# A change to a kernel

A Trainium2 kernel in raw Bass. Each change is traced through the code before it is run; then its result is given, and at the end why.

## The inputs

From the reference program:

~~~python
kernel_name = 'mk_pixart_resid_d1_seqx_r4_3ef942'
~~~

The reference program's inputs, by name, type and shape:

~~~text
x: float32 [8, 512, 256]
ctx_1024: float32 [8, 64, 256]
condB_tau: float32 [8]
fside_BxS2_0: float32 [8, 64]
L0_xcond_Wq: float32 [256, 256]
L0_xcond_bq: float32 [256]
L0_xcond_Wk: float32 [256, 256]
L0_xcond_bk: float32 [256]
L0_xcond_Wv: float32 [256, 256]
L0_xcond_bv: float32 [256]
L0_xcond_Wo: float32 [256, 256]
L0_xcond_bo: float32 [256]
L0_ffn_ln1_w: float32 [256]
L0_ffn_ln2_w: float32 [256]
L0_ffn_Wq: float32 [256, 256]
L0_ffn_bq: float32 [256]
L0_ffn_Wk: float32 [256, 64]
L0_ffn_bk: float32 [64]
L0_ffn_Wv: float32 [256, 64]
L0_ffn_bv: float32 [64]
L0_ffn_qn_w: float32 [16]
L0_ffn_kn_w: float32 [16]
L0_ffn_Wg: float32 [16, 16]
L0_ffn_bg: float32 [16]
L0_ffn_Wo: float32 [256, 256]
L0_ffn_bo: float32 [256]
L0_ffn_Wr: float32 [256, 8]
L0_ffn_br: float32 [8]
L0_ffn_W1: float32 [8, 256, 1024]
L0_ffn_b1: float32 [8, 1024]
L0_ffn_W2: float32 [8, 512, 256]
L0_ffn_b2: float32 [8, 256]
~~~

## The kernel

This version passes the check below. Parts that the changes do not touch are left out, as marked.

~~~python
from contextlib import ExitStack
import numpy as np
import concourse.bass as bass
from concourse import mybir
F32 = mybir.dt.float32
F32R = mybir.dt.float32r
BF16 = mybir.dt.bfloat16
I32 = mybir.dt.int32
U32 = mybir.dt.uint32
ALU = mybir.AluOpType
ACT = mybir.ActivationFunctionType
X = mybir.AxisListType.X
P = 128
B, L, D = 8, 512, 256
S = 64
H, E = 16, 16
KV = 4
HS = H + KV
QKV = (H + 2 * KV) * E
NE, HID = 8, 512
C = D // P
T = L // P
TT = B * T
N = B * L
NT = TT + NE - 1
PAIRS = H // 2
# ... lines 27 to 37 left out
CONST, CONST_N = columns([
    ("ident", P), ("causal", P), ("before", P), ("ones", P), ("same_head", P), ("row", P),
# ... lines 40 to 42 left out
PAR, PAR_N = columns([
    ("c_bo", D), ("bqkv", QKV), ("f_bo", D), ("ln2", D), ("qkn", KV * E), ("qn", KV * E), ("br", NE), ("c_bv", D),
    ("tau", B), ("c_bq", C), ("c_bk", C), ("bg", 1), ("ln1", C), ("Wg", P),
])
WGT, WGT_N = columns([("c_q", D), ("c_o", D), ("qkv", QKV), ("f_o", D), ("r", NE)])
CTX, CTX_N = columns([("c_k", D), ("c_v", D), ("ctx", B * S)])
class Steps:
    def __init__(self, sem, names):
        self.sem, self.names = sem, list(names)
        self.n = len(self.names)
        self.index = {name: i for i, name in enumerate(self.names)}
        assert len(self.index) == self.n
    def value(self, b, name):
        return b * self.n + (self.index[name] + 1)
def wait(eng, steps, b, name):
    v = steps.value(b, name)
    if isinstance(v, int) and v <= 0:
        return
    eng.wait_ge(steps.sem, v)
POINTS = 3 * PAIRS
AT = {"cs0": 0, "cs1": 1, "cT0": 2, "cs2": 3, "co0": 3, "cT1": 4, "cs3": 5, "co1": 5,
      "cT2": 6, "co2": 7, "cT3": 7, "co3": 8, "wo": 10, "ln2": 11, "y": 11, "h": 12, "hT": 13, "qkv0": 14, "qkv1": 15,
      "rope": 16, "norm": 17, "split": 18, "twice": 19, "st0": 21, "st1": 23}
# ... lines 66 to 71 stand in the diff
TILES4 = range(T)
ST0, ST1 = ["stk0", "stq0", "stq1", "stq2", "stq3"], ["stk1", "stq4", "stq5", "stq6", "stq7"]
ST_ACT = ST0[0::2] + ST1[1::2]
NEWTON = [f"{op}{k}" for k in range(3) for op in ("newton_a", "newton_b", "newton_c")]
FRONT_PE = in_order(AT, [(f"co{t}", [f"co{t}"]) for t in TILES4]
                    + [(f"cT{t}", [f"cT{t}0", f"cT{t}1"]) for t in TILES4]
                    + [(f"cs{t}", [f"cs{t}0", f"cs{t}1"]) for t in TILES4]
                    + [("wo", ["wo0", "wo1"]), ("hT", ["hT0", "hT1"]), ("qkv0", ["qkv0", "qkv1"]), ("qkv1", ["qkv2", "qkv3"]),
# ... lines 80 to 91 left out
HEAD_PE, HEAD_ACT = ["xT0", "xT1", "cq0", "cq1"], ["xT0", "xT1"]
HEAD_DVE = ["ln1_stats", "ln1_aggr", "xn", "cq0", "cq1"]
HEAD_POOL = ["ln1_eps", "ln1_rstd", "kbd", "vbd", "xbo"]
# ... lines 95 to 115 left out
SCORE_BANKS = 2
SCORE_BANK = {name: i % SCORE_BANKS for i, name in enumerate(UNITS)}
def before_in_ring(units, bank, name):
    same = [n for n in units if bank[n] == bank[name]]
# ... lines 120 to 128 left out
def build(nc, ins, out):
    with ExitStack() as ctx:
        def sb(name, shape, dt=F32):
            return ctx.enter_context(nc.sbuf_tensor(name, shape, dt))
        def sem(name):
            return ctx.enter_context(nc.semaphore(name))
        banks = ctx.enter_context(nc.psum_tensor("banks", [P, 8, L], F32))
        ps_s, ps_v, ps_f, ps_b = banks[:, 0:2], banks[:, 2:4], banks[:, 4:7], banks[:, 7]
        ps_up = banks[:, 0:4].rearrange("p (d half) n -> p d (half n)", d=2)
        const = sb("const", [P, CONST_N])
# ... lines 139 to 144 left out
        ln_eps, rms_eps = sb("ln_eps", [P, T]), sb("rms_eps", [P, T])
        sq = sb("sq", [P, PAIRS, L], F32R)
        sk = sb("sk", [P, 2, L], F32R)
        WEX = C * 2 * HID + HID // P * D
# ... lines 149 to 162 left out
        kT = take(C, B * S)
        kbd = take(C, PAIRS, S)
        v_all = take(B, D)
        vbd = take(PAIRS, 2 * E)
        x_in = take(T, D)
        xn = take(T, D)
# ... lines 169 to 172 left out
        cs = take(2, H * S)
# ... lines 174 to 180 left out
        par = take(PAR_N)
        wgt = take(C, WGT_N)
        x1 = take(2, T, D)
        y = take(2, T, D)
        qkv = take(T, QKV)
# ... lines 186 to 190 left out
        h2 = take(T, D)
        h2T = gate
        stats = take(3, T, 6)
        mv = take(3, T, 2)
        tiny = take(12, T)
# ... lines 196 to 202 left out
        assert used[0] <= ARENA, used[0]
        ctxw = arena[:, pt_at:pt_at + C * CTX_N].rearrange("p (c n) -> p c n", c=C)
        delta_r = arena[0:3, stack_at:stack_at + B * S]
        delta_s = arena[0:3, stack_at + B * S:stack_at + 2 * B * S]
        delta_parts = arena[0:3, stack_at + 2 * B * S:stack_at + 4 * B * S].bitcast(BF16).rearrange("p (k n) -> p k n", k=4)
        delta3 = sb("delta3", [3, B * S], BF16)
        ones3 = sb("ones3", [3, P], BF16)
        carrier = sb("carrier", [1, 2])
        def wait_apart(eng, steps, b, name):
            wait(eng, steps, b, name)
            if eng is nc.gpsimd:
# ... lines 214 to 216 left out
        def cst(name, rows=P):
            a, n = CONST[name]
            return const[0:rows, a:a + n]
        def prm(name, rows=P):
            a, n = PAR[name]
            return par[0:rows, a:a + n]
        def w(name):
            a, n = WGT[name]
            return wgt[:, :, a:a + n]
        def cx(name):
            a, n = CTX[name]
            return ctxw[:, :, a:a + n]
# ... lines 229 to 236 stand in the diff
        f_dve, f_pool = Steps(sem("front_dve"), FRONT_DVE), Steps(sem("front_pool"), FRONT_POOL)
        a_pe, a_act = Steps(sem("scores_pe"), UNITS), Steps(sem("probs_act"), UNITS)
        a_pool, v_pe = Steps(sem("masked_pool"), MASKS), Steps(sem("attended_pe"), ATTENDED)
        v_dve, n_dve = Steps(sem("values_dve"), ["v"]), Steps(sem("attention_dve"), ["rec0", "n0", "rec1", "n1"])
        b_pe, b_act = Steps(sem("back_pe"), BACK_PE), Steps(sem("back_act"), BACK_ACT)
# ... lines 242 to 248 stand in the diff
            if n in HEAD_PE:
                front_reader[n] = (h_act, n) if n in HEAD_ACT else (h_dve, n)
            elif n in FRONT_ACT:
                front_reader[n] = (f_act, n)
            elif n[:2] == "cs":
                front_reader[n] = (f_dve, "csub" + n[2:])
            elif n[:2] == "wo":
# ... lines 256 to 285 left out
        b2 = take2(NE, D)
        hot_at = at[0]
        res = take2(4, D)
        got = take2(2, 2 * D)
# ... lines 290 to 293 left out
        yo = take2(2, D)
        small = [take2(TT, NE) for _ in range(9)]
        rsmall = take2(12, TT + NE)
        assert at[0] <= ARENA, at[0]
# ... lines 298 to 305 left out
        g_pe, u_pe, t_pe, y_pe = (Steps(sem(name), ["done"]) for name in ("rows_T_pe", "up_pe", "hidden_T_pe", "down_pe"))
        g_act, sig_act, t_act = (Steps(sem(name), ["done"]) for name in ("rows_T_act", "sigmoid_act", "hidden_T_act"))
        ub_dve, hid_dve = (Steps(sem(name), ["done"]) for name in ("up_bias_dve", "hidden_dve"))
        yb_dve, out_dve = (Steps(sem(name), ["done"]) for name in ("down_bias_dve", "output_dve"))
        in_pool, out_pool = (Steps(sem(name), ["done"]) for name in ("rows_in_pool", "rows_out_pool"))
# ... lines 311 to 313 left out
        def expert_weights(sp, e):
            sp.dma_start(wex[:, e, 0:C * 2 * HID].rearrange("p (c n) -> p c n", c=C),
                         ins["W1"][e].rearrange("(c p) n -> p c n", p=P)).then_inc(w_ready[e], 16)
            sp.dma_start(wex[:, e, C * 2 * HID:WEX].rearrange("p (c n) -> p c n", c=HID // P),
                         ins["W2"][e].rearrange("(c p) n -> p c n", p=P)).then_inc(w_ready[e], 16)
        def early_loads(sp):
            for steps in (f_pe, f_act, f_dve, f_pool, h_pe, h_act, h_dve, h_pool):
                sp.wait_ge(steps.sem, B * steps.n)
            for e in range(EARLY):
                expert_weights(sp, e)
        def moe_loads(sp):
            sp.wait_ge(b_dve.sem, B * b_dve.n)
            sp.wait_ge(rows_stored, 32 * B)
            for e in range(NE):
                if e >= EARLY:
                    expert_weights(sp, e)
                sp.dma_start(b1[:, e, :], ins["b1"][e:e + 1, :].to_broadcast([P, 2 * HID])).then_inc(w_ready[e], 16)
                sp.dma_start(b2[:, e, :], ins["b2"][e:e + 1, :].to_broadcast([P, D])).then_inc(w_ready[e], 16)
        def pe_routing(pe):
            pe.wait_ge(r_dve, R_HOT)
            hot = small[2].rearrange("p t e -> p (t e)")
            nc.tensor.matmul(ps_f[:, 0, 0:TT * NE], cst("before"), hot, start=True, stop=True)
            nc.tensor.matmul(ps_f[:, 1, 0:TT * NE], cst("ones"), hot, start=True, stop=True).then_inc(r_pe, 1)
# ... lines 337 to 343 left out
        def dve_routing(dve):
            count = [0]
            def done(inst):
                count[0] += 1
                inst.then_inc(r_dve, 1)
                dve.wait_ge(r_dve, count[0])
            def over_e(v):
                return v.unsqueeze(2).to_broadcast([P, TT, NE])
            v = nc.vector
            tt = v.tensor_tensor
            wait(dve, b_dve, B - 1, "lg")
            dve.wait_ge(rows_stored, 32 * B)
            mx, rank = rsmall[:, 0, 0:TT], cst("rank")
# ... lines 357 to 359 left out
            done(tt(score, eq, rank.unsqueeze(1).to_broadcast([P, TT, NE]), ALU.mult))
            done(v.tensor_reduce(mx, score, X, ALU.max))
            done(tt(hot, score, over_e(mx), ALU.is_equal))
            assert count[0] == R_HOT
# ... lines 364 to 366 left out
            done(v.tensor_copy(tot, ps_f[:, 1, 0:TT * NE].rearrange("p (t e) -> p e t", e=NE)))
            cur, k = tot, 1
            for nxt in (et[1], et[2], et[1], et[2], et[1]):
                v.tensor_copy(nxt[:, :, 0:k], cur[:, :, 0:k])
                done(tt(nxt[:, :, k:], cur[:, :, k:], cur[:, :, 0:TT - k], ALU.add))
# ... lines 372 to 375 left out
            done(tt(et[3], run[:, :, TT - 1:TT].to_broadcast([P, NE, TT]), cst("tile_limit").unsqueeze(1).to_broadcast([P, NE, TT]), ALU.is_gt))
            tiles, first, first_row = rsmall[:, 1, 0:NE], rsmall[:, 2, 0:NE], rsmall[:, 3, 0:NE]
            done(v.tensor_reduce(tiles, et[3], X, ALU.add))
            square = small[7].rearrange("p t e -> p (t e)")[:, 0:NE * NE].rearrange("p (a b) -> p a b", a=NE)
            done(tt(square, tiles.unsqueeze(1).to_broadcast([P, NE, NE]), cst("earlier").rearrange("p (a b) -> p a b", a=NE), ALU.mult))
            done(v.tensor_reduce(first, square, X, ALU.add))
            done(v.tensor_scalar(first_row, first, float(P), None, ALU.mult))
            base = et[3]
            done(tt(base, before, first_row.unsqueeze(2).to_broadcast([P, NE, TT]), ALU.add))
            row_te = small[8]
            done(tt(row_te, ps_f[:, 0, 0:TT * NE].rearrange("p (t e) -> p t e", e=NE), base.rearrange("p e t -> p t e"), ALU.add))
            done(tt(row_te, row_te, hot, ALU.mult))
            row = rsmall[:, 4, 0:TT]
            done(v.tensor_reduce(row, row_te, X, ALU.add))
# ... lines 390 to 396 left out
            done(tt(tile_hot[:, :, 0, :], cst("tile_no").unsqueeze(1).to_broadcast([P, TT, NT + 1]),
                    tile_f.unsqueeze(2).to_broadcast([P, TT, NT + 1]), ALU.is_equal))
            done(v.tensor_scalar(tile_hot[:, :, 1, :], tile_hot[:, :, 0, :], cst("token")[:, 0:1], None, ALU.mult))
            done(tt(tile_hot[:, :, 2, :], tile_hot[:, :, 0, :], cst("tile_no")[:, 0:TT].unsqueeze(2).to_broadcast([P, TT, NT + 1]), ALU.mult))
            assert count[0] == R_TILE_HOT, count[0]
            for t in range(0, TT, HOT_CHUNK):
                done(tt(row_hot[:, t:t + HOT_CHUNK, :], cst("row").unsqueeze(1).to_broadcast([P, HOT_CHUNK, P]),
                        in_tile_f[:, t:t + HOT_CHUNK].unsqueeze(2).to_broadcast([P, HOT_CHUNK, P]), ALU.is_equal))
# ... lines 405 to 407 left out
            done(tt(cmp, cst("tile_no").unsqueeze(2).to_broadcast([P, nt1, NE]), first.unsqueeze(1).to_broadcast([P, nt1, NE]), ALU.is_ge))
            done(v.tensor_reduce(te, cmp, X, ALU.add))
            done(v.tensor_scalar(tile_expert[:], te, -1.0, None, ALU.add))
            dve.wait_ge(r_pe, 2)
            pad = rsmall[:, 11, 0:nt1]
            done(v.tensor_scalar(pad, ps_v[:, 0, 0:nt1], -float(OUT_OF_RANGE), float(OUT_OF_RANGE), ALU.mult, ALU.add))
            token = rsmall[:, 10, 0:nt1]
            done(v.tensor_scalar(token, ps_v[:, 0, 2 * nt1:3 * nt1], float(P), None, ALU.mult))
            done(tt(routed[:, 0, :], token, ps_v[:, 0, nt1:2 * nt1], ALU.add))
            done(tt(routed[:, 1, :], routed[:, 0, :], pad, ALU.add))
            assert count[0] == R_DONE, count[0]
        def tiles(eng, first, step, last):
# ... lines 420 to 423 left out
            with eng.Fori(2, loops) as k:
# ... lines 425 to 429 left out
        def done(eng, steps, j):
            wait(eng, steps, j, "done")
        def no_tile(j):
            return isinstance(j, int) and not 0 <= j < NT
        def expert(eng, j):
            return eng.value_load(tile_expert[0:1, bass.ds(j, 1)], min_val=0, max_val=NE - 1)
        def dma_done(eng, sems, k, d):
            n = 2 * k + d // 2 + 1
            if not (isinstance(n, int) and n <= 0):
                eng.wait_ge(sems[d % 2], n * 16)
        def rows_there(eng, k, d):
            dma_done(eng, rows_got, k, d)
        def stored(eng, k, d):
            dma_done(eng, out_stored, k, d)
        def y_bank(d):
            return ps_f[:, 2, 0:D] if d % 2 else ps_b[:, 0:D]
        def pe_moe(pe):
            pe.wait_ge(r_dve, R_DONE)
            def rows_T(j, k, d):
# ... lines 449 to 452 left out
                for c in range(C):
                    last = nc.tensor.transpose(ps_f[:, 0, c * P:(c + 1) * P], got[:, d % 2, c * P:(c + 1) * P], ident)
# ... lines 455 to 470 left out
            def hidden_T(j, d):
                done(pe, hid_dve, j)
                done(pe, t_act, j - 1)
                for c in range(HID // P):
                    last = nc.tensor.transpose(ps_f[:, 1, c * P:(c + 1) * P], sg[:, d % 2, c * P:(c + 1) * P], ident)
                last.then_inc(t_pe.sem, 1)
            def down(j, d):
# ... lines 478 to 482 left out
                for c in range(HID // P):
                    a = C * 2 * HID + c * D
                    last = nc.tensor.matmul(y_bank(d), actT[:, d % 2, c * P:(c + 1) * P],
                                            wex[:, bass.ds(e, 1), a:a + D].rearrange("p x n -> p (x n)"),
# ... lines 487 to 498 left out
        def act_moe(act):
            act.wait_ge(r_dve, R_DONE)
            def rows_T(j, d):
# ... lines 502 to 505 left out
                nc.scalar.activation(gT[:, d % 2, :, :].rearrange("p c n -> p (c n)"), ps_f[:, 0, 0:C * P], ACT.Copy).then_inc(g_act.sem, 1)
            def residual(j, k, d):
# ... lines 508 to 511 left out
                nc.scalar.activation(res[:, d % 4, :], got[:, d % 2, D:2 * D], ACT.Copy).then_inc(res_act.sem, 1)
            def hidden_T(j, d):
                done(act, t_pe, j)
                done(act, y_pe, j - 2)
                nc.scalar.activation(actT[:, d % 2, :], ps_f[:, 1, :], ACT.Copy).then_inc(t_act.sem, 1)
# ... lines 517 to 534 left out
        def dve_moe(dve):
            def hidden(j, d):
# ... lines 537 to 542 left out
                nc.vector.tensor_tensor(ub[:, d % 2, :], ps_up[:, d % 2, :], b1[:, bass.ds(e, 1), :].rearrange("p x n -> p (x n)"), ALU.add).then_inc(ub_dve.sem, 1)
                done(dve, sig_act, j)
                nc.vector.tensor_tensor(sg[:, d % 2, :], ub[:, d % 2, 0:HID], sg[:, d % 2, :], ALU.mult).then_inc(hid_dve.sem, 1)
            def output(j, k, d):
# ... lines 547 to 551 left out
                nc.vector.tensor_tensor(yo[:, d % 2, :], y_bank(d), b2[:, bass.ds(e, 1), :].rearrange("p x n -> p (x n)"), ALU.add).then_inc(yb_dve.sem, 1)
                done(dve, res_act, j)
                done(dve, yb_dve, j)
                nc.vector.tensor_tensor(yo[:, d % 2, :], yo[:, d % 2, :], res[:, d % 4, :], ALU.add).then_inc(out_dve.sem, 1)
# ... lines 556 to 593 left out
        def bank_free(eng, unit, b, head=True):
            prev, ago = before_in_bank(unit, head)
            st, name = front_reader[prev]
            wait(eng, st, b - ago, name)
        def fb(unit):
            return ps_f[:, FRONT_BANK[unit], :]
        def pe_transposes(unit, b, blocks, steps):
            for i, blk in enumerate(blocks):
# ... lines 602 to 608 stand in the diff
                                            start=(c == 0), stop=(c == C - 1))
            last.then_inc(su_pe, 1)
# ... lines 611 to 617 stand in the diff
                                                start=(c == 0), stop=(c == C - 1))
                last.then_inc(su_pe, 1)
        def pe_head(pe, p, b):
            if p == HEAD_AT["xT"]:
                wait(pe, h_dve, b, "xn")
                for c in range(C):
                    bank_free(pe, f"xT{c}", b)
                    pe_transposes(f"xT{c}", b, [xn[:, t, c * P:(c + 1) * P] for t in range(T)], h_pe)
            if p == HEAD_AT["cq"]:
                wait(pe, h_act, b, "xT1")
                for g in range(C):
                    bank_free(pe, f"cq{g}", b)
                    for c in range(C):
                        last = nc.tensor.matmul(fb(f"cq{g}"), w("c_q")[:, c, g * P:(g + 1) * P], xnT[:, c, :],
                                                start=(c == 0), stop=(c == C - 1))
                    last.then_inc(h_pe.sem, 1)
        def pe_front(pe, p, b, head):
            def at(stage):
                return p == AT[stage]
            def scores(t):
                if t == 0:
                    wait(pe, h_dve, b, "cq1")
                    wait(pe, h_pool, b, "kbd")
                for g in range(C):
                    bank_free(pe, f"cs{t}{g}", b)
                    nc.tensor.matmul(fb(f"cs{t}{g}"), cqT[:, g, t * P:(t + 1) * P], kbd[:, g, :, :].rearrange("p h s -> p (h s)"),
                                     start=True, stop=False)
                    nc.tensor.matmul(fb(f"cs{t}{g}").rearrange("p (h s) -> p h s", h=PAIRS), ones3[:],
                                     delta3[:, bass.ds(b * S, S)].unsqueeze(1).to_broadcast([3, PAIRS, S]),
# ... lines 647 to 652 left out
            def attended(t):
                wait(pe, f_act, b, f"cT{t}1")
                wait(pe, h_pool, b, "vbd")
                bank_free(pe, f"co{t}", b)
                for kind in range(2):
                    for j in range(PAIRS):
                        stationary = cst("pair_ones") if kind else vbd[:, j, :]
# ... lines 660 to 672 left out
            if at("wo"):
                wait(pe, f_dve, b, "co3")
                for k in range(2):
                    bank_free(pe, f"wo{k}", b)
                    for i in range(2):
                        t = 2 * k + i
                        for c in range(C):
                            last = nc.tensor.matmul(fb(f"wo{k}")[:, i * D:(i + 1) * D], coT[:, c, t * P:(t + 1) * P], w("c_o")[:, c, :],
# ... lines 681 to 687 left out
            for k in range(2):
                if at(f"qkv{k}"):
                    wait(pe, f_act, b, "hT1")
                    for t in (2 * k, 2 * k + 1):
                        bank_free(pe, f"qkv{t}", b)
                        for c in range(C):
                            last = nc.tensor.matmul(fb(f"qkv{t}")[:, 0:QKV], xnT[:, c, t * P:(t + 1) * P], w("qkv")[:, c, :],
# ... lines 695 to 703 left out
        def pe_scores(pe, b, s, u):
# ... lines 705 to 712 left out
            m, bank = s // 4, SCORE_BANK[f"s{s}{u}"]
            for x, kb, a, width in UNIT_PARTS[u]:
                last = nc.tensor.matmul(ps_s[:, bank, a:a + width], sk[x * 64:(x + 1) * 64, m, kb * P:(kb + 1) * P],
                                        sq[x * 64:(x + 1) * 64, s, kb * P:kb * P + width], start=True, stop=True)
            last.then_inc(a_pe.sem, 1)
        def pe_attended(pe, b, q, kb):
# ... lines 719 to 724 left out
            slot, ones = q % 2, cst("slot_ones")
# ... lines 726 to 733 left out
        def back_free(eng, unit, b):
            i = BACK_PE.index(unit)
            st, name = back_reader[BACK_PE[i - 1]]
            wait(eng, st, b if i else b - 1, name)
        def pe_back(pe, p, b):
            for c in range(C):
                if p == BACK_AT[f"z{c}"]:
                    back_free(pe, f"z{c}", b)
                    wait(pe, n_dve, b, f"n{c}")
                    nc.tensor.matmul(ps_b, wg, aoT[:, c, :], start=True, stop=True).then_inc(b_pe.sem, 1)
            for k in range(2):
                if p == BACK_AT[f"wo{k}"]:
                    wait(pe, b_dve, b, "gated")
                    back_free(pe, f"wo{k}", b)
                    for i in range(2):
                        t = 2 * k + i
                        for c in range(C):
                            last = nc.tensor.matmul(ps_b[:, i * D:(i + 1) * D], aoT[:, c, t * P:(t + 1) * P], w("f_o")[:, c, :],
# ... lines 752 to 774 left out
        def pe_iteration(pe, i, head, front, attn, back):
            for p in range(POINTS):
# ... lines 777 to 779 left out
                tile = attend_at(p, i, attn, back)
                if tile:
                    pe_attended(pe, *tile)
                if back:
                    pe_back(pe, p, i - 1)
                if front:
                    pe_front(pe, p, i + 1, head)
# ... lines 787 to 793 stand in the diff
            with eng.Fori(2, B - 2) as i:
                iteration(eng, i, True, True, True, True)
            iteration(eng, B - 2, False, True, True, True)
            iteration(eng, B - 1, False, False, True, True)
            iteration(eng, B, False, False, False, True)
        def act_evacuate(dst, unit, b, first=None):
            wait(nc.scalar, f_pe, b, unit)
            nc.scalar.activation(dst, fb(unit), ACT.Copy).then_inc(f_act.sem, 1)
        def act_head(act, p, b):
            if p == HEAD_AT["xT"]:
                wait(act, f_pe, b - 1, "qkv3")
                for c in range(C):
                    wait(act, h_pe, b, f"xT{c}")
                    nc.scalar.activation(xnT[:, c, :], fb(f"xT{c}"), ACT.Copy).then_inc(h_act.sem, 1)
        def act_front(act, p, b):
# ... lines 809 to 822 left out
            if at("h"):
                wait(act, f_dve, b, "y")
                wait(act, f_pool, b, "rms")
                for t in range(T):
                    last = nc.scalar.activation(xn[:, t, :], y[:, bass.ds(b % 2, 1), t, :].rearrange("p a d -> p (a d)"), ACT.Copy,
                                                scale=tiny[:, 5, t:t + 1])
# ... lines 829 to 832 left out
            if at("qkv1"):
                wait(act, f_dve, b, "qkv3")
                wait(act, f_dve, b - 1, "meansq")
                nc.scalar.activation(squares, qkv[:, :, 0:HS * E], ACT.Square).then_inc(f_act.sem, 1)
# ... lines 837 to 848 left out
        def st_evacuate(eng, n, b):
            wait(eng, f_pe, b, n)
            if n[2] == "k":
                m = int(n[3])
                wait(eng, a_pe, b - 1, f"s{4 * m + 3}{U - 1}")
                dst = sk[:, m, :]
            else:
                s = int(n[3])
                wait(eng, a_pe, b - 1, f"s{s}{U - 1}")
# ... lines 858 to 862 left out
        def act_attn(act, b, s, u):
# ... lines 864 to 867 left out
            nc.scalar.activation(pt[:, s % 4, UNIT_AT[u]:UNIT_AT[u + 1]], ps_s[:, SCORE_BANK[f"s{s}{u}"], 0:UNIT_AT[u + 1] - UNIT_AT[u]], ACT.Exp, scale=SCALE).then_inc(a_act.sem, 1)
        def act_back(act, p, b):
            for c in range(C):
                if p == BACK_AT[f"z{c}"]:
                    wait(act, b_pe, b - 1, "lg")
                    wait(act, b_pe, b, f"z{c}")
                    nc.scalar.activation(gate[:, c, :], ps_b, ACT.Tanh, bias=tiny[:, 6, 0:1], scale=0.5).then_inc(b_act.sem, 1)
# ... lines 875 to 878 left out
        def act_iteration(act, i, head, front, attn, back):
            for p in range(POINTS):
                if attn:
                    for u in POINT_UNITS[p % 3]:
                        act_attn(act, i, p // 3, u)
                if back:
                    act_back(act, p, i - 1)
                if front:
# ... lines 887 to 913 stand in the diff
            done(nc.vector.tensor_copy(delta_parts[:, 1, :], delta_s))
            done(nc.vector.tensor_tensor(delta_r, delta_s, delta_parts[:, 1, :], ALU.subtract))
            done(nc.vector.tensor_copy(delta_parts[:, 2, :], delta_r))
            done(nc.vector.tensor_scalar(delta_s, delta_parts[:, 0, :], cst("part", 3)[:, 0:1], None, ALU.mult))
# ... lines 918 to 924 stand in the diff
            last.then_inc(st.sem, 1)
            wait_apart(dve, st, b, names[0])
            for t in range(T):
                last = nc.vector.bn_aggr(mv[:, k, t, :], stats[:, k, t, :])
            last.then_inc(st.sem, 1)
        def dve_head(dve, p, b):
            if p == HEAD_AT["ln1"]:
                dve.wait_ge(x_loaded, b * 16 + 16)
                wait(dve, h_pool, b - 1, "ln1_rstd")
                dve_stats(dve, 0, lambda t: x_in[:, t, :], b, h_dve, ["ln1_stats"])
            if p == HEAD_AT["xn"]:
                wait(dve, h_pool, b, "ln1_rstd")
                wait(dve, f_pe, b - 1, "hT1")
                for t in range(T):
                    last = nc.vector.tensor_scalar(xn[:, t, :], x_in[:, t, :], mv[:, 0, t, 0:1], tiny[:, 1, t:t + 1], ALU.subtract, ALU.mult)
                last.then_inc(h_dve.sem, 1)
            if p == HEAD_AT["cq"]:
                wait(dve, f_pe, b - 1, "wo1")
                for g in range(C):
                    wait(dve, h_pe, b, f"cq{g}")
                    nc.vector.tensor_scalar(cqT[:, g, :], fb(f"cq{g}"), prm("c_bq")[:, g:g + 1], prm("tau")[:, bass.ds(b, 1)],
                                            ALU.add, ALU.mult).then_inc(h_dve.sem, 1)
        def dve_front(dve, p, b):
            def at(stage):
                return p == AT[stage]
            def softmax_shift(t):
                wait(dve, f_pe, b, f"cs{t}1")
                nc.vector.tensor_reduce(cmax[:, t % 2, :], ps_f[:, 0:C].rearrange("p g (h s) -> p (g h) s", h=PAIRS), X, ALU.max).then_inc(f_dve.sem, 1)
                wait(dve, f_dve, b, f"cmax{t}")
                wait(dve, f_pe, *((b, f"cT{t - 2}1") if t >= 2 else (b - 1, f"cT{t + 2}1")))
                for g in range(C):
                    nc.vector.tensor_tensor(cs[:, t % 2, g * L:(g + 1) * L].rearrange("p (h s) -> p h s", h=PAIRS),
                                            ps_f[:, g, :].rearrange("p (h s) -> p h s", h=PAIRS),
                                            cmax[:, t % 2, g * PAIRS:(g + 1) * PAIRS].unsqueeze(2).to_broadcast([P, PAIRS, S]),
# ... lines 959 to 971 left out
            if at("wo"):
                wait(dve, h_pool, b, "xbo")
                wait(dve, b_pool, b - 2, "res")
                for k in range(2):
                    wait(dve, f_pe, b, f"wo{k}")
                    nc.vector.tensor_tensor(x1[:, bass.ds(b % 2, 1), 2 * k:2 * k + 2, :].rearrange("p a t d -> p (a t) d"),
                                            fb(f"wo{k}").rearrange("p (t d) -> p t d", t=2), x_in[:, 2 * k:2 * k + 2, :],
                                            ALU.add).then_inc(f_dve.sem, 1)
# ... lines 980 to 982 left out
            if at("y"):
# ... lines 984 to 986 left out
                for t in range(T):
                    last = nc.vector.tensor_scalar(y[:, bass.ds(b % 2, 1), t, :].rearrange("p a d -> p (a d)"),
                                                   x1[:, bass.ds(b % 2, 1), t, :].rearrange("p a d -> p (a d)"),
                                                   mv[:, 1, t, 0:1], tiny[:, 3, t:t + 1], ALU.subtract, ALU.mult)
                last.then_inc(f_dve.sem, 1)
            for k in range(2):
                if not at(f"qkv{k}"):
# ... lines 994 to 997 left out
                for t in (2 * k, 2 * k + 1):
                    wait(dve, f_pe, b, f"qkv{t}")
                    nc.vector.tensor_tensor(qkv[:, t, :], fb(f"qkv{t}")[:, 0:QKV], prm("bqkv"), ALU.add).then_inc(f_dve.sem, 1)
            qk = qkv[:, :, 0:HS * E].rearrange("p t (h e) -> p t h e", e=E)
# ... lines 1002 to 1004 left out
            if at("rope"):
                wait(dve, f_dve, b, "qkv3")
                cos = cst("cos").rearrange("p (t e) -> p t e", t=T)
                for half in range(2):
                    last = nc.vector.tensor_tensor(ra[:, :, :, 8 * half:8 * half + 8], qk[:, :, :, 8 * half:8 * half + 8],
                                                   cos.unsqueeze(2).to_broadcast([P, T, HS, 8]), ALU.mult)
                last.then_inc(f_dve.sem, 1)
                wait(dve, f_act, b, "square")
                nc.vector.tensor_reduce(qk_ms, squares.rearrange("p t (h e) -> p (t h) e", e=E), X, ALU.add).then_inc(f_dve.sem, 1)
                wait(dve, f_dve, b, "meansq")
                nc.vector.tensor_scalar(qk_ms, qk_ms, 1.0 / E, RMS_EPS, ALU.mult, ALU.add).then_inc(f_dve.sem, 1)
# ... lines 1016 to 1018 left out
                nc.vector.tensor_scalar(qk_rs.bitcast(I32), qk_rs.bitcast(I32), -1.0, float(0x5F375A86), ALU.mult, ALU.add).then_inc(f_dve.sem, 1)
                before = "guess"
                for k in range(3):
# ... lines 1022 to 1026 left out
                    nc.vector.scalar_tensor_tensor(qk_rs, qk_t, 1.5, qk_rs, ALU.add, ALU.mult).then_inc(f_dve.sem, 1)
                    before = f"newton_c{k}"
            if at("norm"):
                wait(dve, f_pool, b, "rope")
                wait(dve, f_dve, b, "newton_c2")
                nc.vector.tensor_tensor(flat_a.rearrange("p (h e) -> p h e", e=E), flat_a.rearrange("p (h e) -> p h e", e=E),
                                        qk_rs.unsqueeze(2).to_broadcast([P, T * HS, E]), ALU.mult).then_inc(f_dve.sem, 1)
                wait(dve, f_dve, b, "qnorm")
                keys = rope_a[:, :, H * E:HS * E]
                nc.vector.tensor_tensor(keys, keys, prm("qkn").unsqueeze(1).to_broadcast([P, T, KV * E]), ALU.mult).then_inc(f_dve.sem, 1)
# ... lines 1037 to 1053 left out
        def dve_values(dve, b):
            wait(dve, f_dve, b, "qkv3")
            wait(dve, v_pe, b - 1, ATTENDED[-1])
            for t in range(T):
                last = nc.vector.tensor_copy(v_pad[:, t, :, E:2 * E], qkv[:, t, HS * E:].rearrange("p (g e) -> p g e", e=E))
# ... lines 1059 to 1066 left out
        def dve_back(dve, p, b):
            fg, fa = gate[:, :, :].rearrange("p c n -> p (c n)"), aoT[:, :, :].rearrange("p c n -> p (c n)")
            if p == BACK_AT["gated"]:
                wait(dve, b_act, b, "gate1")
                nc.vector.scalar_tensor_tensor(fa, fg, 1.0, fa, ALU.add, ALU.mult).then_inc(b_dve.sem, 1)
            yb = y[:, bass.ds(b % 2, 1), :, :].rearrange("p a t d -> p (a t) d")
            for k in range(2):
                if p == BACK_AT[f"wo{k}"]:
                    wait(dve, f_pool, b, "ybo")
                    wait(dve, b_pe, b, f"wo{k}")
                    nc.vector.tensor_tensor(yb[:, 2 * k:2 * k + 2, :], ps_b.rearrange("p (t d) -> p t d", t=2), yb[:, 2 * k:2 * k + 2, :],
                                            ALU.add).then_inc(b_dve.sem, 1)
# ... lines 1079 to 1082 left out
            if p == BACK_AT["h2"]:
# ... lines 1084 to 1087 left out
                for t in range(T):
                    last = nc.vector.tensor_scalar(h2[:, t, :], yb[:, t, :], tiny[:, 10, t:t + 1], None, ALU.mult)
                last.then_inc(b_dve.sem, 1)
            if p == BACK_AT["lg"]:
                wait(dve, b_pe, b, "lg")
                nc.vector.tensor_tensor(logits[:, bass.ds(b * T, T), :], ps_b[:, 0:T * NE].rearrange("p (t e) -> p t e", t=T),
                                        prm("br").unsqueeze(1).to_broadcast([P, T, NE]), ALU.add).then_inc(b_dve.sem, 1)
        def dve_iteration(dve, i, head, front, attn, back):
            for p in range(POINTS):
# ... lines 1097 to 1104 left out
                    dve_front(dve, p, i + 1)
                if back:
                    dve_back(dve, p, i - 1)
                if head:
                    dve_head(dve, p, i + 2)
        def pool_setup(pool):
            nc.gpsimd.memset(ln_eps[:], LN_EPS)
# ... lines 1112 to 1118 stand in the diff
            nc.gpsimd.tensor_tensor(dst, src, eps, ALU.add).then_inc(steps.sem, 1)
            wait(nc.gpsimd, steps, b, names[0])
# ... lines 1121 to 1132 stand in the diff
                                                   cst("head_of").unsqueeze(2).to_broadcast([P, PAIRS, S]), ALU.mult)
                last.then_inc(h_pool.sem, 1)
                wait(pool, f_pe, b - 1, "co3")
                nc.gpsimd.tensor_tensor(vbd.rearrange("p j (x e) -> p j x e", x=2), v_all[:, bass.ds(b, 1), :].rearrange("p a (j x e) -> p (a j) x e", x=2, e=E),
                                        cst("half").unsqueeze(1).unsqueeze(3).to_broadcast([P, PAIRS, 2, E]), ALU.mult).then_inc(h_pool.sem, 1)
            if p == HEAD_AT["xn"]:
                wait(pool, h_dve, b, "xn")
                nc.gpsimd.tensor_tensor(x_in, x_in, prm("c_bo").unsqueeze(1).to_broadcast([P, T, D]), ALU.add).then_inc(h_pool.sem, 1)
        def pool_front(pool, p, b):
# ... lines 1142 to 1145 left out
            if at("ln2"):
                wait(pool, f_dve, b, "ln2_aggr")
                rsqrt(tiny[:, 3, :], mv[:, 1, :, 1], ln_eps[:], f_pool, b, ["ln2_eps"])
                wait(pool, f_pool, b, "ln2_rstd")
                ew(tiny[:, 4, :], tiny[:, 3, :], tiny[:, 3, :], ALU.mult)
                wait(pool, f_pool, b, "rstd2")
                ew(tiny[:, 11, :], tiny[:, 4, :], mv[:, 1, :, 1], ALU.mult)
                wait(pool, f_pool, b, "meansq")
                rsqrt(tiny[:, 5, :], tiny[:, 11, :], rms_eps[:], f_pool, b, ["rms_eps"])
            if at("hT"):
                wait(pool, f_act, b, "h")
                yb = y[:, bass.ds(b % 2, 1), :, :].rearrange("p a t d -> p (a t) d")
                ew(yb, yb, prm("f_bo").unsqueeze(1).to_broadcast([P, T, D]), ALU.add)
            if at("rope"):
                wait(pool, f_dve, b, "qkv3")
                qk = qkv[:, :, 0:HS * E].rearrange("p t (h e) -> p t h e", e=E)
                rb = rope_b[:, :, :].rearrange("p t (h e) -> p t h e", e=E)
                for lo, hi, name in ((0, 8, "negsin"), (8, 0, "sin")):
                    ew(rb[:, :, :, lo:lo + 8], qk[:, :, :, hi:hi + 8],
                       cst(name).rearrange("p (t e) -> p t e", t=T).unsqueeze(2).to_broadcast([P, T, HS, 8]), ALU.mult)
                wait(pool, f_pool, b, "sin2")
                wait(pool, f_dve, b, "cosmul")
                ew(rope_a[:, :, :], rope_a[:, :, :], rope_b[:, :, :], ALU.add)
        def pool_mask(pool, b, s, v):
# ... lines 1170 to 1174 left out
            nc.gpsimd.tensor_tensor(d, d, cst("causal").unsqueeze(1).unsqueeze(1).to_broadcast([P, 2, d.shape[2], P]), ALU.mult).then_inc(a_pool.sem, 1)
        def pool_back(pool, p, b):
# ... lines 1177 to 1180 left out
            if p == BACK_AT["rms"]:
                wait(pool, b_dve, b, "aggr")
                ew(tiny[:, 7, :], mv[:, 2, :, 0], mv[:, 2, :, 0], ALU.mult)
                wait(pool, b_pool, b, "msq")
                ew(tiny[:, 8, :], tiny[:, 7, :], mv[:, 2, :, 1], ALU.add)
                wait(pool, b_pool, b, "ms")
                rsqrt(tiny[:, 10, :], tiny[:, 8, :], rms_eps[:], b_pool, b, ["rms_eps"])
            if p == BACK_AT["res"]:
                wait(pool, b_dve, b, "h2")
                ew(yb, xb, yb, ALU.add)
            if p == BACK_AT["weight"]:
                wait(pool, b_dve, b, "h2")
                ew(h2, h2, prm("ln2").unsqueeze(1).to_broadcast([P, T, D]), ALU.mult)
        def pool_iteration(pool, i, head, front, attn, back):
            for p in range(POINTS):
                if attn:
                    pool_mask(pool, i, p // 3, p % 3)
                if back:
                    pool_back(pool, p, i - 1)
                if front:
                    pool_front(pool, p, i + 1)
                if head:
                    pool_head(pool, p, i + 2)
# ... lines 1204 to 1214 stand in the diff
            def store_rows(b):
                rows = rows_dram[bass.ds(b * L, L), :].rearrange("(t p) d -> p t d", p=P)
                wait(sp, b_pool, b, "h2w")
                sp.dma_start(rows[:, :, 0:D], h2).then_inc(rows_stored, 16)
                wait(sp, b_pool, b, "res")
# ... lines 1220 to 1225 stand in the diff
                store_rows(b - 2)
            early_loads(sp)
            store_rows(B - 2)
            store_rows(B - 1)
# ... lines 1230 to 1235 stand in the diff
            pe_routing(pe)
# ... lines 1237 to 1248 stand in the diff
        @block.gpsimd
# ... lines 1250 to 1255 stand in the diff
    p, t = np.arange(P), np.arange(T)
    inv_freq = (1.0 / 10000.0 ** (np.arange(0, E, 2, dtype=np.float32) / E)).astype(np.float32)
    angle = ((t[None, :, None] * P + p[:, None, None]).astype(np.float32) * inv_freq).astype(np.float32)
    rows = {
        "ident": np.eye(P), "causal": p[:, None] <= p[None, :], "before": p[:, None] < p[None, :], "ones": np.ones((P, P)),
        "same_head": p[:, None] // E == p[None, :] // E, "row": np.tile(p, (P, 1)),
        "head_of": p[:, None] // E == np.arange(PAIRS), "half": p[:, None] // S == np.arange(2),
# ... lines 1263 to 1268 left out
        "pair_ones": p[:, None] // S == np.arange(2 * E) // E,
# ... lines 1270 to 1272 left out
def kernel(**inputs):
# ... lines 1274 to 1285 left out
    par = {
        "c_bo": row(c["bo"]), "bqkv": row(np.concatenate([f["bq"][cols], f["bk"], f["bv"]])), "f_bo": row(f["bo"]), "ln2": row(f["ln2_w"]),
        "qkn": row(np.tile(f["kn_w"], KV)), "qn": row(np.tile(f["qn_w"], KV)), "br": row(f["br"]), "c_bv": row(c["bv"]),
        "tau": row(a["condB_tau"]), "c_bq": col(c["bq"]), "c_bk": col(c["bk"]),
        "bg": np.tile(f["bg"], PAIRS)[:, None], "ln1": col(f["ln1_w"]), "Wg": np.tile(f["Wg"], (PAIRS, PAIRS)),
    }
    wgt = np.concatenate([c["Wq"].T, c["Wo"].T, f["Wq"][:, cols], f["Wk"], f["Wv"], f["Wo"][rows_o, :], f["Wr"]], axis=1)
    ctxw = np.concatenate([c["Wk"].T, c["Wv"].T, a["ctx_1024"].reshape(B * S, D).T], axis=1)
    arrays = {
        "x": a["x"].reshape(N, D), "const": shape_constants(), "par": np.concatenate([par[name] for name in PAR], axis=1),
        "delta": a["fside_BxS2_0"].reshape(1, -1), "wgt": wgt, "ctxw": ctxw, "W1": f["W1"], "W2": f["W2"], "b1": f["b1"], "b2": f["b2"],
# ... lines 1297 to 1299 left out
    ins = {k: nc.dram_tensor(f"in_{k}", v.shape, mybir.dt.from_np(v.dtype), kind="ExternalInput").ap() for k, v in arrays.items()}
    out = nc.dram_tensor("out", (N, D), F32, kind="ExternalOutput").ap()
    build(nc, ins, out)
    r = run_bass_kernel_spmd(nc, [{f"in_{k}": v for k, v in arrays.items()}], core_ids=[0])
    return r.results[0]["out"].reshape(B, L, D)
~~~

## The check

Each version is built for the chip and then run in the instruction-level simulator with its race detector on. The run must end, and the outputs must be finite and agree with the reference within bounds. A version can fail by a data race, a semaphore race, a deadlock, NaN or inf, wrong values, a read of memory that it has not written, or a refusal by the build. The simulator fills memory that was never written with NaN and refuses most reads of bytes that still belong to an earlier tile.

## Change 1, to the kernel above

~~~diff
--- before.py
+++ after.py
@@ -66,6 +66,7 @@
 for t in range(T):
     AT[f"exp{t}"] = AT[f"cs{t}"] + 1
 HEAD_AT = {"ln1": 14, "kbd": 15, "xn": 15, "xT": 17, "cq": 18}
+HEAD_POINTS = sorted(set(HEAD_AT.values()))
 BACK_AT = {"z0": 4, "z1": 6, "gated": 6, "wo0": 7, "wo1": 8, "rms": 9, "h2": 9, "res": 9, "weight": 10, "hT0": 14, "hT1": 16, "lg": 18}
 def in_order(at, stages):
     return [name for p in range(POINTS) for stage, names in stages if at[stage] == p for name in names]
@@ -229,8 +230,8 @@
         ident = cst("ident")
         wg = prm("Wg")
         rows_dram = nc.dram_tensor("rows_scratch", (N, 2 * D), F32, kind="Internal").ap()
-        SETUP_LOADS = 5
-        SETUP_DVE = 2 + B + 15
+        SETUP_WEIGHTS = 15
+        SETUP_DVE = SETUP_WEIGHTS + C + B
         f_pe, f_act = Steps(sem("front_pe"), FRONT_PE), Steps(sem("front_act"), FRONT_ACT)
         h_pe, h_act = Steps(sem("head_pe"), HEAD_PE), Steps(sem("head_act"), HEAD_ACT)
         h_dve, h_pool = Steps(sem("head_dve"), HEAD_DVE), Steps(sem("head_pool"), HEAD_POOL)
@@ -242,7 +243,7 @@
         b_dve, b_pool = Steps(sem("back_dve"), BACK_DVE), Steps(sem("back_pool"), BACK_POOL)
         x_loaded = sem("x_loaded")
         rows_stored = sem("rows_stored")
-        loaded = sem("loaded")
+        const_loaded, weights_loaded, context_loaded = sem("const_loaded"), sem("weights_loaded"), sem("context_loaded")
         su_pe, su_dve, su_pool = sem("setup_pe"), sem("setup_dve"), sem("setup_pool")
         front_reader = {}
         for n in BANKED:
@@ -602,7 +603,8 @@
                 last = nc.tensor.transpose(fb(unit)[:, i * P:(i + 1) * P], blk, ident)
             last.then_inc(steps.sem, 1)
         def pe_setup(pe):
-            pe.wait_ge(loaded, 16 * SETUP_LOADS)
+            pe.wait_ge(context_loaded, 16)
+            wait(pe, h_dve, 0, "cq1")
             for g in range(C):
                 for c in range(C):
                     last = nc.tensor.matmul(ps_f[:, g, :], cx("c_k")[:, c, g * P:(g + 1) * P], cx("ctx")[:, c, :],
@@ -611,7 +613,7 @@
             for b in range(B):
                 bank = ps_s[:, b % SCORE_BANKS, 0:D]
                 if b >= SCORE_BANKS:
-                    pe.wait_ge(su_dve, 2 + b - SCORE_BANKS + 1)
+                    pe.wait_ge(su_dve, SETUP_WEIGHTS + C + b - SCORE_BANKS + 1)
                 for x in range(2):
                     for c in range(C):
                         last = nc.tensor.matmul(bank[x * S:(x + 1) * S, :], cx("ctx")[:, c, b * S:(b + 1) * S], cx("c_v")[:, c, :],
@@ -787,7 +789,6 @@
                 if head:
                     pe_head(pe, p, i + 2)
         def pipeline(eng, iteration):
-            iteration(eng, -2, True, False, False, False)
             iteration(eng, -1, True, True, False, False)
             iteration(eng, 0, True, True, True, False)
             iteration(eng, 1, True, True, True, True)
@@ -887,27 +888,18 @@
                     act_front(act, p, i + 1)
                 if head:
                     act_head(act, p, i + 2)
-        def dve_setup(dve):
-            count = [0]
+        def dve_steps(dve, count):
             def done(inst, then=True):
                 count[0] += 1
                 inst.then_inc(su_dve, 1)
                 if then:
                     dve.wait_ge(su_dve, count[0])
-            dve.wait_ge(loaded, 16 * SETUP_LOADS)
-            dve.wait_ge(su_pe, 1)
-            for g in range(C):
-                done(nc.vector.tensor_scalar(kT[:, g, :], ps_f[:, g, :], prm("c_bk")[:, g:g + 1], None, ALU.add), False)
-            for b in range(B):
-                dve.wait_ge(su_pe, 2 + b)
-                bank = ps_s[:, b % SCORE_BANKS, 0:D]
-                done(nc.vector.tensor_tensor(v_all[:, b, :], bank, prm("c_bv"), ALU.add), False)
-            done(nc.vector.tensor_tensor(wgt[:, :, WGT["qkv"][0]:WGT["qkv"][0] + QKV], w("qkv"),
-                                    prm("ln1").unsqueeze(2).to_broadcast([P, C, QKV]), ALU.mult))
-            done(nc.vector.tensor_scalar(w("f_o"), w("f_o"), 0.5, None, ALU.mult))
-            done(nc.vector.tensor_tensor(prm("qkn"), prm("qkn"), prm("qn"), ALU.mult))
-            done(nc.vector.tensor_tensor(wg, prm("Wg"), cst("same_head"), ALU.mult))
-            done(nc.vector.tensor_scalar(tiny[:, 6, 0:1], prm("bg"), 0.5, None, ALU.mult))
+            return done
+        def dve_setup_weights(dve):
+            count = [0]
+            done = dve_steps(dve, count)
+            dve.wait_ge(const_loaded, 32)
+            dve.wait_ge(weights_loaded, 32)
             done(nc.vector.tensor_scalar(delta_r, delta_r, SCALE, None, ALU.mult))
             done(nc.vector.tensor_copy(delta_parts[:, 0, :], delta_r))
             done(nc.vector.tensor_tensor(delta_s, delta_r, delta_parts[:, 0, :], ALU.subtract))
@@ -918,7 +910,22 @@
             done(nc.vector.scalar_tensor_tensor(delta_r, delta_parts[:, 1, :], cst("part", 3)[:, 1:2], delta_s, ALU.mult, ALU.add))
             done(nc.vector.scalar_tensor_tensor(delta3[:], delta_parts[:, 2, :], cst("part", 3)[:, 2:3], delta_r, ALU.mult, ALU.add))
             done(nc.vector.memset(ones3[:], 1.0))
-            assert count[0] == SETUP_DVE
+            done(nc.vector.tensor_tensor(w("qkv"), w("qkv"), prm("ln1").unsqueeze(2).to_broadcast([P, C, QKV]), ALU.mult))
+            done(nc.vector.tensor_scalar(w("f_o"), w("f_o"), 0.5, None, ALU.mult))
+            done(nc.vector.tensor_tensor(prm("qkn"), prm("qkn"), prm("qn"), ALU.mult))
+            done(nc.vector.tensor_tensor(wg, prm("Wg"), cst("same_head"), ALU.mult))
+            done(nc.vector.tensor_scalar(tiny[:, 6, 0:1], prm("bg"), 0.5, None, ALU.mult))
+            assert count[0] == SETUP_WEIGHTS, count[0]
+        def dve_setup_context(dve):
+            count = [SETUP_WEIGHTS]
+            done = dve_steps(dve, count)
+            dve.wait_ge(su_pe, 1)
+            for g in range(C):
+                done(nc.vector.tensor_scalar(kT[:, g, :], ps_f[:, g, :], prm("c_bk")[:, g:g + 1], None, ALU.add), False)
+            for b in range(B):
+                dve.wait_ge(su_pe, 2 + b)
+                done(nc.vector.tensor_tensor(v_all[:, b, :], ps_s[:, b % SCORE_BANKS, 0:D], prm("c_bv"), ALU.add), False)
+            assert count[0] == SETUP_DVE, count[0]
         def dve_stats(dve, k, src, b, st, names):
             for t in range(T):
                 last = nc.vector.bn_stats(stats[:, k, t, :], src(t))
@@ -1112,7 +1119,9 @@
             nc.gpsimd.memset(rms_eps[:], RMS_EPS)
             nc.gpsimd.memset(half_power[:], -0.5).then_inc(su_pool, 1)
             nc.gpsimd.memset(v_pad, 0.0).then_inc(su_pool, 1)
-            pool.wait_ge(su_dve, 2)
+            pool.wait_ge(su_pool, 2)
+        def pool_scale_keys(pool):
+            pool.wait_ge(su_dve, SETUP_WEIGHTS + C)
             nc.gpsimd.tensor_scalar(kT.rearrange("p c n -> p (c n)"), kT.rearrange("p c n -> p (c n)"), SCALE, 0.0,
                                     ALU.mult, ALU.add).then_inc(su_pool, 1)
         def rsqrt(dst, src, eps, steps, b, names):
@@ -1121,12 +1130,12 @@
             nc.gpsimd.tensor_tensor(dst, dst, half_power[:], ALU.pow).then_inc(steps.sem, 1)
         def pool_head(pool, p, b):
             if p == HEAD_AT["ln1"]:
+                wait(pool, h_dve, b, "ln1_aggr")
+                rsqrt(tiny[:, 1, :], mv[:, 0, :, 1], ln_eps[:], h_pool, b, ["ln1_eps"])
+            if p == HEAD_AT["kbd"]:
                 if isinstance(b, int) and b == 0:
                     pool.wait_ge(su_pool, 3)
                     pool.wait_ge(su_dve, SETUP_DVE)
-                wait(pool, h_dve, b, "ln1_aggr")
-                rsqrt(tiny[:, 1, :], mv[:, 0, :, 1], ln_eps[:], h_pool, b, ["ln1_eps"])
-            if p == HEAD_AT["kbd"]:
                 wait(pool, f_pe, b - 1, "cs31")
                 for g in range(C):
                     last = nc.gpsimd.tensor_tensor(kbd[:, g, :, :], kT[:, g, bass.ds(b * S, S)].unsqueeze(1).to_broadcast([P, PAIRS, S]),
@@ -1204,11 +1213,6 @@
         block = ctx.enter_context(nc.Block())
         @block.sync
         def _(sp):
-            sp.dma_start(const[:], ins["const"]).then_inc(loaded, 16)
-            sp.dma_start(par, ins["par"]).then_inc(loaded, 16)
-            sp.dma_start(delta_r, ins["delta"].to_broadcast([3, B * S])).then_inc(loaded, 16)
-            sp.dma_start(ctxw, ins["ctxw"].rearrange("(c p) n -> p c n", p=P)).then_inc(loaded, 16)
-            sp.dma_start(wgt, ins["wgt"].rearrange("(c p) n -> p c n", p=P)).then_inc(loaded, 16)
             def load_x(b):
                 wait(sp, f_dve, b - 1, "x1_1")
                 sp.dma_start(x_in, ins["x"][bass.ds(b * L, L), :].rearrange("(t p) d -> p t d", p=P)).then_inc(x_loaded, 16)
@@ -1220,6 +1224,11 @@
                 half = b % 2
                 sp.dma_start(rows[:, :, D:2 * D], y[:, bass.ds(half, 1), :, :].rearrange("p a t d -> p (a t) d")).then_inc(rows_stored, 16)
             load_x(0)
+            sp.dma_start(const[:], ins["const"]).then_inc(const_loaded, 16)
+            sp.dma_start(par, ins["par"]).then_inc(const_loaded, 16)
+            sp.dma_start(delta_r, ins["delta"].to_broadcast([3, B * S])).then_inc(weights_loaded, 16)
+            sp.dma_start(wgt, ins["wgt"].rearrange("(c p) n -> p c n", p=P)).then_inc(weights_loaded, 16)
+            sp.dma_start(ctxw, ins["ctxw"].rearrange("(c p) n -> p c n", p=P)).then_inc(context_loaded, 16)
             load_x(1)
             with sp.Fori(2, B) as b:
                 load_x(b)
@@ -1230,6 +1239,10 @@
             moe_loads(sp)
         @block.tensor
         def _(pe):
+            pe.wait_ge(const_loaded, 32)
+            pe.wait_ge(weights_loaded, 32)
+            for p in HEAD_POINTS:
+                pe_head(pe, p, 0)
             pe_setup(pe)
             pe.wait_ge(su_dve, SETUP_DVE)
             pipeline(pe, pe_iteration)
@@ -1237,12 +1250,18 @@
             pe_moe(pe)
         @block.scalar
         def _(act):
+            for p in HEAD_POINTS:
+                act_head(act, p, 0)
             act.wait_ge(su_dve, SETUP_DVE)
             pipeline(act, act_iteration)
             act_moe(act)
         @block.vector
         def _(dve):
-            dve_setup(dve)
+            for p in HEAD_POINTS:
+                if p == HEAD_AT["cq"]:
+                    dve_setup_weights(dve)
+                dve_head(dve, p, 0)
+            dve_setup_context(dve)
             pipeline(dve, dve_iteration)
             dve_routing(dve)
             dve_moe(dve)
@@ -1250,6 +1269,10 @@
         def _(pool):
             assert pool is nc.gpsimd
             pool_setup(pool)
+            for p in HEAD_POINTS:
+                if p == HEAD_AT["kbd"]:
+                    pool_scale_keys(pool)
+                pool_head(pool, p, 0)
             pipeline(pool, pool_iteration)
             pool_moe(pool)
 def shape_constants():
~~~

### Trace

1. The diff in order.
- `HEAD_POINTS` = sorted set of {14, 15, 15, 17, 18} = [14, 15, 17, 18].
- `SETUP_WEIGHTS` = 15; `SETUP_DVE` = 15 + C + B = 25, the same total as 2 + 8 + 15.
- `loaded` is split into `const_loaded`, `weights_loaded`, `context_loaded`.
- `pe_setup` waits for the context and `h_dve` `cq1`; its bank wait on `su_dve` moves to 15 + 2 + b - 1. Banks: `ps_f` 0 and 1, `ps_s` 0 and 1.
- `pipeline` loses iteration -2.
- `dve_setup` becomes `dve_setup_weights` (delta, wgt, par, tiny) and `dve_setup_context` (`kT`, `v_all`).
- `pool_setup` ends at `su_pool` 2; the scaling of `kT` moves to `pool_scale_keys`.
- In `pool_head` the waits for 3 and `SETUP_DVE` move from `ln1` to `kbd`.
- SP issues `x_in` first, then const, par, delta, wgt, ctxw.
- Each compute block runs head 0 by hand.

2. Does removing iteration -2 lose or repeat a head? The old call passed i = -2, so head b = 0 only. The new loops run b = 0 at 14, 15, 17, 18, and iteration -1 runs b = 1. The middle `Fori(2, B - 2)` runs b = 4..7, and `B - 2` has head False. Iterations 0 and 1 give b = 2 and 3. In all eight heads, so `B * steps.n` in `early_loads` is still reached and not exceeded. No other stage was on at -2.

3. DVE counts. In `dve_setup_weights`: scale, copy 0, subtract, copy 1, subtract, copy 2, `tensor_scalar`, two `scalar_tensor_tensor`, memset. That is 10. The lines that the diff skips before 918 are printed in the kernel above, so nothing is hidden among them. Five more (`qkv`, `f_o`, `qkn`, `wg`, `tiny` 6) give 15, as the assert asks. Context: count starts at 15, two `kT` writes give 17, eight `v_all` writes give 25. Both asserts hold.

4. PE bank reuse in `pe_setup`. At b = 2 the wait is 15 + 2 + 0 + 1 = 18, which is the increment of `v_all[:, 0]`, the reader of `ps_s` bank 0. At b = 5 it is 21, the increment of `v_all[:, 3]`, bank 1. At b = 7 it is 23, the one for b = 5. Each is the right reader. Increments come from one engine, whose queue the Trainium skill describes as strict FIFO, so a count names one instruction.

5. Can the four engines and SP block each other in head 0?
- SP: `load_x(0)` waits on a value ≤ 0, skipped; five loads issue with no wait; only `load_x(1)` waits, for `f_dve` `x1_1` of batch 0. Nothing in head 0 needs it.
- DVE at 14: `x_loaded` 16, the `h_pool` wait for b = -1 is skipped; stats, aggr.
- Pool: `su_pool` 2 is met by its own memsets; then `ln1_aggr`, then `rsqrt` gives `ln1_rstd`. Then point 15 stops at `su_dve` 17.
- DVE at 15: `ln1_rstd` is there, writes `xn`. At 18: loads 32 and 32, 15 steps, then `h_pe` `cq0`.
- PE: loads, `h_dve` `xn`, transposes; ACT copies to `xnT`; PE `cq0`, `cq1`; DVE writes `cqT`.
- PE: `context_loaded`, `cq1`, K matmuls, `su_pe` 1; DVE `kT` gives 17; Pool scales, then waits for 25. PE and DVE go through the eight V steps without Pool. Then all enter the pipeline.
DVE never waits for `kbd`, `vbd` or `xbo` before 25. No cycle.

6. Does `pe_setup` overwrite a front bank in use? It writes `ps_f[:, g, :]` for g = 0, 1, which the head used for `xT` or `cq`. `wait(pe, h_dve, 0, "cq1")` covers both `cq` reads on DVE. PE already passed `wait(pe, h_act, b, "xT1")`, so ACT's reads are over. In the other direction, iteration -1 writes `cs00`, whose `bank_free` names a head or earlier reader and not the `kT` read; `pe.wait_ge(su_dve, SETUP_DVE)` before `pipeline` covers the `kT` and `v_all` reads. Within head 0 every unit calls `bank_free` as before, and values for batch -1 are ≤ 0 and skipped. No bank is shared by two engines at once.

7. First reads of the loads. PE reads `ident` and `c_q` after 32 and 32. `cst("part")`, `prm("c_bq")` and `prm("tau")` are read on DVE after both waits, since `dve_setup_weights` comes before `dve_head` at 18. DVE at 14 and 15 reads only `x_in`, `stats`, `mv`, `tiny` 1. ACT reads only PSUM. Pool's `ln1` uses `mv`, `ln_eps`, `half_power`; its first uses of const and par come after `su_dve` 17, which follows DVE's load waits. `ctxw` is read only by PE after `context_loaded` 16. Each wait equals the full sum of its DMAs (two times 16, or one), so no partial count can satisfy it, as the skill's DMA page requires.

8. `ln_eps` and `rms_eps` are memset without an increment, and Pool waits for 2 on later memsets. The skill's GPSIMD page warns about cores reading partitions another core wrote; here the operations are per partition, and each core stays on its own 16. The waited instructions stand behind them in the queue. `v_pad` is memset before `su_pool` 2, and DVE's later write in `dve_values` follows through `h_pool` `ln1_rstd`. Closed.

9. `kT` scaling: DVE's writes are 16 and 17, Pool waits for exactly `SETUP_WEIGHTS + C` = 17, increments `su_pool` to 3, and `kbd` waits for 3. `vbd` reads `v_all` after 25. DVE's concurrent `v_all` writes are other bytes than `kT`.

10. New concurrency in wgt, par and tiny. While PE reads `w("c_q")` (columns 0 to 255 of each c), DVE may write `w("qkv")` and `w("f_o")`, which begin at columns 512 and 896. Disjoint bytes, interleaved only through c. Readers of `qkv` and `f_o` on PE come after 25. `tiny[:, 6]` is not the row Pool writes for `ln1` (`tiny` 1), and that Pool write is already finished. `qkn`, `wg` and `tiny` 6 are first read in front or back stages, after 25 for PE and ACT, and on DVE itself after its own `done` waits.

11. Overlays. Formerly nothing of head 0 but the `x_in` load ran before the setup finished; now `xn`, `xnT`, `cqT`, `stats`, `mv` are written while `delta_r` at `stack_at` and `ctxw` at `pt_at` are live. Could these share bytes? `xn`, `stats` and `mv` have their own `take` calls. `ctxw` needs 2 * (256 + 256 + 512) = 2048 floats from `pt_at`, the delta area 4 * 512 = 2048 from `stack_at`. The sizes of the regions starting there, and the definitions of `xnT` and `cqT`, are left out. The names point to the probabilities and the stacked queries and keys, which belong to attention and `split`/`twice`, later than 25. Nothing printed places a head buffer there, so the question stays at that.

12. `x_in`: `xbo` of batch 0 waits for `h_dve` `xn`, and `load_x(1)` waits for `x1_1`, which itself waits for `xbo`. The next head's `xn` write waits for `hT1` of batch 0. Unchanged and sufficient.

13. Weighing. No printed fault was found: counts, banks, loads and cycle all close. The riskiest new access is the K matmul into `ps_f` straight after head 0, closed by `wait(pe, h_dve, 0, "cq1")` together with the later wait for `SETUP_DVE`. What remains is the unseen arena layout, where an alias would appear as a data race. The forecast is a pass.

Verdict before the run: it passes the check (chance of passing: 89 in 100).

### Result

The version passed the check.

## Why change 1 passed

A near version failed with a data race:

~~~text
RaceCondition: Single-core race (core 0)
READ(ln_eps) without proper synchronization with prior op WRITE(ln_eps) which is Pool instruction #5, but this READ is only synchronized with Pool instructions through #4.
Prior Instruction I-8246 :  PL Memset out=[dt.float32@ln_eps_set:[[4, 128], [1, 4]]] mode=Const constant=925353388 
Current Instruction I-8251 :  PL TensorTensor wait:S[head_dve]>=2 out=[dt.float32@arena_set+43019:[[45600, 128], [1, 4]]] in=[dt.float32@arena_set+42992:[[45600, 128], [2, 4]], dt.float32@ln_eps_set:[[4, 128], [1, 4]]] op=AluOpType.add  update:S[head_pool]++1
~~~

From that version to this one:

~~~diff
--- before.py
+++ after.py
@@ -1120,4 +1120,5 @@
             nc.gpsimd.memset(half_power[:], -0.5).then_inc(su_pool, 1)
             nc.gpsimd.memset(v_pad, 0.0).then_inc(su_pool, 1)
+            pool.wait_ge(su_pool, 2)
         def pool_scale_keys(pool):
             pool.wait_ge(su_dve, SETUP_WEIGHTS + C)
~~~

The easiest break is on Pool itself. `pool_setup` writes `ln_eps`, `rms_eps` and `half_power`, and head 0 reads `ln_eps` in the first `rsqrt`. Before the change, `pool_head` at `ln1` waited for `su_pool` 3 and `su_dve` `SETUP_DVE` when `b == 0`. The change moves both waits down to `kbd`, and drops `pool.wait_ge(su_dve, 2)` from `pool_setup`.

What remains before the read is `wait(nc.gpsimd, h_dve, b, "ln1_aggr")`, which concerns DVE only. `pool.wait_ge(su_pool, 2)` fills the gap: it needs the increments of the `half_power` and `v_pad` memsets, both issued after the `ln_eps` memset.

The near version lacks just that line. Its message names `READ(ln_eps)` by I-8251 against the Memset I-8246, "Pool instruction #5", with Pool synchronized only through #4; the read carries only `S[head_dve]>=2`. The deciding rule is the message's: a Pool read of an earlier Pool write needs a wait reaching that write, or an explicit drain.

The Trainium skill's GPSIMD page demands this only where a different core wrote the partitions. Here both operands cover 128 partitions from the same start, so each core reads what it wrote. On that the message is stricter than the page; a chip run is not run.

The trace in hindsight. The forecast was right. Step 8 decided it: "Pool waits for 2 on later memsets" is the line that the near version lacks. The step also leaned on "each core stays on its own 16", which the near message shows does not satisfy the checker without the wait. It did not set the wait against the two moved out of `ln1`, and step 13 ranked the K matmul as riskier. The counts recompute: 10 and 5 give 15, then 17 and 25; the bank waits are 18, 21 and 23. Step 11 rested on the left-out arena layout; the pass shows no overlap that this checker objects to, and settles nothing about the chip.

To carry over. When setup is split so that a first stage starts earlier and its start-up waits move down, list every buffer that the stage reads, same-engine Pool memsets included, and find the wait that now reaches each write.
